# A change to a kernel

A Trainium2 kernel in Tile. Each change is traced through the code before it is run; then its result is given, and at the end why.

## The inputs

From the reference program:

~~~python
kernel_name = 'mk_adj_resnorm_d4_adj_512_239d31'
~~~

The reference program's inputs, by name, type and shape:

~~~text
x: float32 [3327, 512]
adj: int32 [3327, 3327]
L0_gnn_W: float32 [8, 512, 64]
L0_gnn_a1: float32 [8, 64]
L0_gnn_a2: float32 [8, 64]
L1_gnn_W_self: float32 [512, 512]
L1_gnn_b_self: float32 [512]
L1_gnn_W_nb: float32 [512, 512]
L1_gnn_b_nb: float32 [512]
L1_gnn_W_comb: float32 [1024, 512]
L1_gnn_b_comb: float32 [512]
L2_gnn_W_nb: float32 [512, 512]
L2_gnn_b_nb: float32 [512]
L2_gnn_W_line: float32 [512, 512]
L2_gnn_b_line: float32 [512]
L3_gnn_W: float32 [4, 128, 128]
L3_gnn_a: float32 [4, 256]
~~~

## The kernel

This version passes the check below. Parts that the changes do not touch are left out, as marked.

~~~python
from contextlib import ExitStack
import concourse.bass as bass
import concourse.tile as tile
from concourse import mybir
from concourse.masks import make_identity
from concourse._compat import with_exitstack
F32 = mybir.dt.float32
BF16 = mybir.dt.bfloat16
FP8 = mybir.dt.float8e4
F32R = mybir.dt.float32r
I32 = mybir.dt.int32
I8 = mybir.dt.int8
# ... lines 13 to 17 left out
AX = mybir.AxisListType
PSUM = bass.MemoryType.PSUM
DRAM = bass.MemoryType.DRAM
P = 128
BIG = 1e30
EPS = 1e-5
GAT_ALPHA = 0.2
# ... lines 25 to 48 left out
):
    nc = tc.nc
    N, D = x.shape
    NB = (N + P - 1) // P
    NP = NB * P
    LAST = N - (NB - 1) * P
    DC = D // P
    def row(src, n, rows=P):
        return bass.AP(tensor=src.tensor, offset=src.offset, ap=[[0, rows], [1, n]])
    const = ctx.enter_context(tc.tile_pool(name="const", bufs=1))
    dram = ctx.enter_context(tc.tile_pool(name="dram", bufs=1, space=DRAM))
    ident = const.tile([P, P], F32, name="ident")
# ... lines 61 to 67 left out
    ones = const.tile([P, 1], F32, name="ones")
# ... lines 69 to 76 left out
    deg = const.tile([P, NB], F32, name="deg")
# ... lines 78 to 107 left out
        mv = fin.tile([P, 2], F32, name="mv")
        nc.vector.bn_aggr(mv, st)
        rs = fin.tile([P, 1], F32, name="rs")
# ... lines 111 to 120 left out
        for c0 in range(0, n, P):
# ... lines 122 to 129 left out
        M = OUT + 1 if FUSED else OUT
        HM = H * M
        with ExitStack() as lay:
            keep = lay.enter_context(tc.tile_pool(name=lname + "keep", bufs=1))
# ... lines 134 to 144 left out
            with tc.tile_pool(name=lname + "pw", bufs=1) as wp, \
# ... lines 146 to 157 left out
                    pt = ps.tile([P, DC, P], F32, name="pt")
                    for c in range(DC):
                        nc.tensor.transpose(pt[:, c, :], xb[:, c * P:(c + 1) * P], ident)
                    xt = xp.tile([P, DC, P], F32, name="xt")
                    nc.scalar.copy(xt, pt)
                    pw = ps.tile([P, H, OUT], F32, name="pw")
                    pf = ps.tile([P, 2 * H], F32, name="pf")
# ... lines 165 to 218 left out
                    tc.tile_pool(name=lname + "sp", bufs=2, space=PSUM) as ps:
# ... lines 220 to 252 left out
                ps = pm.enter_context(tc.tile_pool(name=lname + "mp", bufs=2, space=PSUM))
# ... lines 254 to 267 left out
                        acc = ps.tile([P, 2, 512], F32, name="acc")
# ... lines 269 to 304 left out
                            pt = ps.tile([P, G, M], F32, name="pt", tag="tr")
# ... lines 306 to 323 left out
    def aggregate(lname, src, dst, edge, rrow, load_weights, dense):
        with ExitStack() as lay:
            one = lay.enter_context(tc.tile_pool(name=lname + "1", bufs=1))
            two = lay.enter_context(tc.tile_pool(name=lname + "2", bufs=2))
            three = lay.enter_context(tc.tile_pool(name=lname + "3", bufs=3))
            fin = lay.enter_context(tc.tile_pool(name=lname + "f", bufs=2))
            pa = lay.enter_context(tc.tile_pool(name=lname + "pa", bufs=1, space=PSUM))
            ps = lay.enter_context(tc.tile_pool(name=lname + "ps", bufs=2, space=PSUM))
# ... lines 332 to 335 left out
            for b0, nb in chunks(4):
                W = nb * P
# ... lines 338 to 341 left out
                acc = pa.tile([P, DC, 512], F32, name="acc")
# ... lines 343 to 349 left out
                at = two.tile([P, DC, 4 * P], F32, name="at")
                for c in range(DC):
                    nc.vector.tensor_mul(at[:, c, :W], acc[:, c, :W], rr[:, :W])
                xt = two.tile([P, DC, 4 * P], F32, name="xt")
                for c in range(DC):
                    pt = ps.tile([P, 512], F32, name="pt")
# ... lines 356 to 360 left out
        wt = one.tile([P, DC, D], F32, name=name)
# ... lines 362 to 364 left out
            pt = ps.tile([P, 512], F32, name="pt")
# ... lines 366 to 369 left out
    def l0_weights(wp, xp):
        H, _, OUT = l0_w.shape
# ... lines 372 to 375 left out
        for s, src in enumerate((l0_a1, l0_a2)):
# ... lines 377 to 384 left out
        wn = one.tile([P, DC, D], F32, name="wn")
# ... lines 386 to 388 left out
        bc = one.tile([P, D], F32, name="bc")
# ... lines 390 to 395 left out
    def l1_dense(one, fin, ps, weights, b0, nb, at, xt, xr, dst):
        ws, wn, wc, bc, bs = weights
        W = nb * P
# ... lines 399 to 401 left out
                pt = ps.tile([P, 512], F32, name="pt")
# ... lines 403 to 407 left out
            po = ps.tile([P, D], F32, name="po")
# ... lines 409 to 419 left out
        wn = transposed_weight(one, two, ps, l2_w_nb, "wn")
# ... lines 421 to 427 left out
        wn, wl, bn, bl = weights
# ... lines 429 to 431 left out
                po = ps.tile([P, D], F32, name="po")
# ... lines 433 to 444 left out
    def l3_weights(wp, xp):
        H, K, OUT = l3_w.shape
# ... lines 447 to 453 left out
        table = (((raw, r), (raw, i), (raw, j), (raw, k)),
# ... lines 455 to 466 left out
    gat("l3", xs_d[2], out, l3_w.shape[0], l3_w.shape[2], l3_weights, False)
HEAVY = ((0, 9, 1760, 120, 9, 3), (9, 18, 1792, 120, 9, 3), (18, 27, 1792, 120, 9, 3))
CAPS = (0, 2368, 1856, 1568, 1376, 1280, 1152, 1088, 1024, 992, 928, 896, 864, 832, 800, 768, 768, 736, 704,
        704, 672, 672, 672, 640, 640, 608)
SLOTS = (0, 48, 40, 40, 32, 32, 32, 32, 32) + (24,) * 17
# ... lines 472 to 485 stand in the diff
        self.cuts, self.room, self.K, self.rounds, self.at = cuts, room, K, rounds, at
        L = self.L = -(-room // P)
        self.idx = pool.tile([P, L], U32, name=f"idx{name}")
        self.dst = pool.tile([P, L], BF16, name=f"dst{name}")
        self.nmid = pool.tile([P, 1], F32, name=f"nmid{name}")
    def places(self, c):
        return min(P, self.room - c * P)
class Banks:
    def __init__(self, rest, **pools):
        self.rest, self.pools, self.shared = rest, pools, {}
    def tile(self, *args, **kw):
        tag = kw.pop("tag", kw["name"])
        tag = self.shared.get(tag, tag)
        return self.pools.get(tag, self.rest).tile(*args, tag=tag, **kw)
class Ring:
    def __init__(self, width, *tiles):
        self.parts = [t[:, :t.shape[1] // width * width].rearrange("p (n w) -> p n w", w=width) for t in tiles]
        self.part, self.at, self.live = 0, 0, []
    def ahead(self):
        left = self.parts[self.part].shape[1] - self.at
        return left if left > 1 else self.parts[(self.part + 1) % len(self.parts)].shape[1]
    def take(self, g):
        while self.at + g > self.parts[self.part].shape[1]:
            self.part, self.at = (self.part + 1) % len(self.parts), 0
        part, at = self.part, self.at
        self.at += g
        assert all(part != q or at + g <= a or a + n <= at for q, a, n in self.live)
        self.live.append((part, at, g))
        return self.parts[part][:, at:at + g, :]
    def done(self):
        self.live.pop(0)
class Stages:
    def __init__(self):
        self.live = []
    def add(self, stages):
        self.live.append(stages)
    def step(self):
        for stages in list(self.live):
            if next(stages, self) is self:
                self.live.remove(stages)
    def drain(self, between=lambda: None):
        while self.live:
            self.step()
            between()
@with_exitstack
def sparse_path(ctx, tc, flag_i, x, adj, l0_w, l0_a1, l0_a2, l1_w_self, l1_b_self, l1_w_nb, l1_b_nb,
                l1_w_comb, l1_b_comb, l2_w_nb, l2_b_nb, l2_w_line, l2_b_line, l3_w, l3_a, out):
    nc = tc.nc
    N, D = x.shape
    NB = (N + P - 1) // P
    NP = NB * P
    LAST = N - (NB - 1) * P
    DC = D // P
    HW = NP // 2
    assert LAST == P - 1 and NB % 2 == 0
    def row(src, n, rows=P):
        return bass.AP(tensor=src.tensor, offset=src.offset, ap=[[0, rows], [1, n]])
    def pool_in(lay, name, bufs=1, **kw):
        return lay.enter_context(tc.tile_pool(name=name, bufs=bufs, reuse_waits="tile", **kw))
    const = pool_in(ctx, "s_const")
    dram = ctx.enter_context(tc.tile_pool(name="s_dram", bufs=1, space=DRAM))
    keep = pool_in(ctx, "s_keep")
# ... lines 548 to 550 left out
        parts = HEAVY if b == 0 else ((0, SEGMENTS[b], CAPS[b], SLOTS[b], SEGMENTS[b], 1),)
        total = parts[-1][1]
        lists.append([])
        for q, (s0, s1, room, K, n, rounds) in enumerate(parts):
# ... lines 555 to 557 left out
    NL = sum(map(len, lists))
# ... lines 559 to 566 left out
    deg = keep.tile([P, NB], F32, name="deg")
# ... lines 568 to 570 left out
    def iota(name, n, dtype, step, base, mult, pool=const):
# ... lines 572 to 575 left out
    ident = const.tile([P, P], F32, name="s_ident")
# ... lines 577 to 579 left out
    ones = const.tile([P, P], F32, name="s_ones")
# ... lines 581 to 583 left out
    slot = iota("slot", KMAX, I16, 1, 0, 0)
# ... lines 585 to 591 left out
    before = const.tile([P, P], BF16, name="before")
# ... lines 593 to 596 left out
    step = const.tile([P, P], F32, name="step")
# ... lines 598 to 606 left out
    nc.gpsimd.memset(point5, 0.5)
    H0, _, OUT0 = l0_w.shape
    H3, _, OUT3 = l3_w.shape
    ROWS = N + 2
# ... lines 611 to 617 stand in the diff
    def store(dst_d, b, t, shift=0):
        for p0, p1 in rows_of(b):
            nc.sync.dma_start(dst_d[shift + b * P + p0:shift + b * P + p1, :], t[p0:p1])
    def load(t, src_d, b):
        if b == NB - 1:
            nc.gpsimd.memset(t[96:P, :], 0.0)
        for p0, p1 in rows_of(b):
            nc.sync.dma_start(t[p0:p1], src_d[b * P + p0:b * P + p1, :])
    def transposed(pool, ps, src, xsum=None, b=0):
        pt = ps.tile([P, DC, P], F32, name="pt", tag="tr")
        for c in range(DC):
            nc.tensor.transpose(pt[:, c, :], src[:, c * P:(c + 1) * P], ident)
        xt = pool.tile([P, DC, P], F32, name="xt")
# ... lines 631 to 639 left out
    def times(ps, xt, w):
        po = ps.tile([P, D], F32, name="po")
        for c in range(DC):
            nc.tensor.matmul(po, xt[:, c, :], w[:, c], start=c == 0, stop=c == DC - 1)
        return po
# ... lines 645 to 647 left out
        mv = fin.tile([P, 2], F32, name="mv")
# ... lines 649 to 651 left out
        for _ in range(AHEAD):
            yield
        rs = fin.tile([P, 1], F32, name="rs")
# ... lines 655 to 667 left out
        nc.scalar.activation(r0, r0, AF.Exp, scale=-0.5)
        yield
        return newton(fin, mv, r0)
    def newton(fin, mv, r0):
        rs = fin.tile([P, 1], F32, name="rs")
        nc.vector.scalar_tensor_tensor(rs, mv[:, 1:2], EPS, r0, ALU.add, ALU.mult)
        nc.vector.scalar_tensor_tensor(rs, rs, -0.5, r0, ALU.mult, ALU.mult)
        nc.vector.scalar_tensor_tensor(rs, rs, 1.5, r0, ALU.add, ALU.mult)
        return rs
    def pieces(t3, t, src=None):
        src = t if src is None else src
        nc.scalar.copy(t3[:, 0], src)
        yield
        nc.vector.tensor_sub(t, src, t3[:, 0])
        yield
# ... lines 683 to 692 stand in the diff
        nm = fin.tile([P, 1], F32, name="nm")
        nc.vector.scalar_tensor_tensor(nm, mv[:, 0:1], -1.0, rs, ALU.mult, ALU.mult)
        nc.scalar.activation(o, y, AF.Identity, bias=nm, scale=rs)
    def structure(big, mid, ps, m0):
# ... lines 697 to 708 left out
        def masks(b, ab):
# ... lines 710 to 717 left out
        for k, b in enumerate(order):
# ... lines 719 to 725 left out
                lone = mid.tile([P, 1], F32, name="lone")
                nc.vector.tensor_scalar(lone, deg[:, b:b + 1], 0.0, None, ALU.is_equal)
            for q, l in enumerate(lists[b]):
# ... lines 729 to 754 left out
                some = mid.tile([P, K], F32, name="some")
# ... lines 756 to 779 left out
                W = K + 2
# ... lines 781 to 806 left out
    def groups(ring, blocks=range(NB)):
# ... lines 808 to 827 left out
    def kept(sall, b, at, g):
        return None if sall is None or b == 0 else sall[:, first[b] + at:first[b] + at + g, :]
    def select(pool, which, c0, g, dtype=F32, s=None):
        kw = {} if s is None else dict(saturate=False)
        s = pool.tile([P, GROUP, P], dtype, name="sel") if s is None else s
        nc.vector.tensor_tensor(s[:, :g, :], lane1[:, None, :].to_broadcast([P, g, P]),
                                which[:, c0:c0 + g, None].to_broadcast([P, g, P]), ALU.is_equal, **kw)
        return s
    class Gat:
        def __init__(self, name, table, H, OUT, w, k):
            self.table, self.H, self.OUT, self.w, self.k = table, H, OUT, w, k
            self.M = OUT + 2
# ... lines 840 to 846 stand in the diff
                pw.append(ps.tile([P, self.w.shape[3]], F32, name="po"))
                for c in range(DC):
                    nc.tensor.matmul(pw[s], xt[:, c, :], self.w[:, c, s, :], start=c == 0, stop=c == DC - 1)
            return pw
# ... lines 851 to 857 stand in the diff
                nc.scalar.copy(self.fall[:, :2 * H, b].rearrange("p (k t h) -> p k t h", k=2, t=2)[:, :, s, :],
                               by_head[:, :, 0:OUT + 2:OUT + 1].rearrange("p h k -> p k h"))
            store(self.table, b, tb.rearrange("p h m -> p (h m)"), 2)
        def finish(self, pool, ps):
            H, OUT = self.H, self.OUT
            mean = pool.tile([1, H, self.M], F32, name="mean")
            xs = pool.tile([P, DC], F32, name="xs")
            nc.vector.tensor_reduce(xs, self.xsum, AX.X, ALU.add)
            pmean = ps.tile([1, D], F32, name="pmean", tag="po")
# ... lines 867 to 872 left out
            mx = pool.tile([P, n], F32, name="mx")
            f1, f2 = self.fall[:, :H, :], self.fall[:, H:2 * H, :]
# ... lines 875 to 880 left out
            pt = ps.tile([P, DC, P], F32, name="ptm", tag="tr")
            nc.tensor.transpose(pt[:n, 0, :], mx, ident)
            mc = pool.tile([n, 1], F32, name="mc")
            nc.vector.tensor_reduce(mc, pt[:n, 0, :], AX.X, ALU.max)
            dg = pool.tile([n, n], F32, name="dgm")
            nc.vector.tensor_scalar(dg, ident[:n, :n], mc, None, ALU.mult)
            pb = ps.tile([P, 512], F32, name="pb", tag="tr")
            nc.tensor.matmul(pb[:, :n], ones[:n, :], dg, start=True, stop=True)
            bc = pool.tile([P, n], F32, name="bc")
            nc.vector.tensor_copy(bc, pb[:, :n])
            nc.vector.tensor_copy(mean[:, :, OUT], bc[0:1, :H])
            nc.vector.tensor_scalar(mean[:, :, OUT + 1], bc[0:1, :H], GAT_ALPHA, None, ALU.mult)
# ... lines 893 to 899 stand in the diff
            u = self.fall[:, H:2 * H, :]
            v = self.fall[:, 2 * H:, :]
            nc.vector.tensor_sub(u, f1, sh)
            nc.vector.scalar_tensor_tensor(v, f1, GAT_ALPHA, sh, ALU.mult, ALU.subtract)
            for _ in pieces(self.own, self.fall[:, H:, :]):
                pass
            sp = pool.tile([P, H], F32, name="sp")
            nc.vector.tensor_add(sp, bc[:, :H], bc[:, H:2 * H])
            mxs = mx[:, 0:1]
            nc.vector.tensor_reduce(mxs, sp, AX.X, ALU.max)
# ... lines 910 to 980 stand in the diff
            H, OUT, M = self.H, self.OUT, self.M
            hh = H // 2
            G = gather(ring, self.table, l, c0, g)
            m = l.places(c0 + g - 1)
            for p0 in range(m, P, 32):
                nc.scalar.copy(G[p0:p0 + 32, g - 1].rearrange("p (h m) -> p h m", m=M)[:, :, OUT:],
                               zeros[p0:p0 + 32, :2 * H].rearrange("p (h s) -> p h s", s=2))
            far = sp.tile([P, GROUP * P], I16, name="far")
            nc.scalar.activation(far[:, :g * P], place[:, c0 * P:(c0 + g) * P], AF.Abs, bias=l.nmid, scale=2.0)
            yield
            have = kept(sall, b, at, g)
# ... lines 992 to 994 left out
            pg = pone.tile([P, 512], F32, name="pg")
# ... lines 996 to 1001 left out
            S = sp.tile([P, GROUP, P], F32, name="sel")
# ... lines 1003 to 1022 left out
            if at == 0:
                accs[b] = [pacc.tile([P, hh, M], F32, name="acc") for s in range(2)]
            for c in range(g):
                m = l.places(c0 + c)
                for s in range(2):
                    nc.tensor.matmul(accs[b][s], S[:m, c, :], G[:m, c, s * hh * M:(s + 1) * hh * M],
                                     start=at + c == 0, stop=at + c == chunks_of[b] - 1)
            ring.done()
            if at + g == chunks_of[b]:
                done(b, accs.pop(b))
        def summed(self, fin, acc, xb):
# ... lines 1034 to 1040 stand in the diff
            for s in range(2):
                for k in range(hh):
                    nc.scalar.activation(h[:, s, k], acc[s][:, k, :OUT], AF.Identity, scale=rden[:, s, k])
            hq = h.rearrange("p s h o -> p (s h o)")
            e = fin.tile([P, D], F32, name="e")
            nc.scalar.activation(e, hq, AF.Exp)
            yield
            nc.vector.scalar_tensor_tensor(hq, hq, 0.0, xb, ALU.max, ALU.add)
            nc.vector.scalar_tensor_tensor(e, e, 1.0, hq, ALU.min, ALU.add)
            mv = moments(fin, e)
            rs = yield from (rstd if self.k == 0 else power)(fin, mv)
            return e, mv, rs
    def by_heads(w, c, H):
        return w[:, c].rearrange("p s (h m) -> p s h m", h=H // 2)[:, :, :, 1:1 + D // H]
    def score_weights(w, tmp, a, H, OUT):
        hh = H // 2
# ... lines 1057 to 1065 left out
    row0 = wpool.tile([P, NB, P], FP8, name="row0")
    near0 = wpool.tile([P, NB, P], FP8, name="near0")
    xres = [wpool.tile([P, D], F32, name=f"xres{b}") for b in range(NB)]
    lay, listlay, wxlay = ExitStack(), ExitStack(), ExitStack()
    room = pool_in(ctx, "s_rows")
    rows = room.tile([P, RING], F32, name="gt", tag="ring")
    big = pool_in(listlay, "l0big")
    def lent(n, dtype=F32):
        nonlocal free
        at, free = free, free + n * mybir.dt.size(dtype) // 4
        return rows[:, at:free].bitcast(dtype)
    free = 0
# ... lines 1078 to 1080 left out
    wn = pool_in(lay, "l1wn", side="right").tile([P, DC, D], F32, name="wn1")
    work = Stages()
    with ExitStack() as pro:
# ... lines 1084 to 1088 left out
        ps = Banks(ps1, po=ps3, tr=ps2)
# ... lines 1090 to 1098 left out
        for s, src in enumerate((l0_a1, l0_a2)):
# ... lines 1100 to 1111 left out
        def fused_weights():
            wc = lent(2 * DC * D).rearrange("p (c o) -> p c o", o=D)
            nc.sync.dma_start(wc, l1_w_comb.rearrange("(c p) o -> p c o", p=P))
            bc = wp.tile([P, D], F32, name="bcomb")
# ... lines 1116 to 1120 left out
            for s, (src, o) in enumerate(((l1_w_self, wx), (l1_w_nb, wn))):
                for i in range(DC):
# ... lines 1123 to 1127 left out
                    po = times(ps, rt, wc[:, s * DC:(s + 1) * DC, :])
                    nc.scalar.copy(o[:, i, :], po)
            pb = ps.tile([P, D], F32, name="po")
            for k in range(2 * DC):
                bb = wp.tile([P, P], F32, name="bb", bufs=2)
                nc.vector.tensor_copy(bb, bs[:, k].to_broadcast([P, P]))
# ... lines 1134 to 1145 stand in the diff
            nc.vector.tensor_tensor_scan(so_far, m0, m0, 0.0, ALU.add, ALU.bypass)
            for o in (row0, near0):
                if o is near0:
                    nc.vector.scalar_tensor_tensor(near, so_far, KEEP, m0, ALU.is_le, ALU.mult)
                for c0 in range(0, NB, 8):
                    g = min(8, NB - c0)
                    yield
                    pt = banks.tile([P, 8, P], BF16, name="lp")
                    for c in range(g):
                        src = m0 if o is row0 else near
# ... lines 1156 to 1179 left out
    pools = (Ring(H0 * (OUT0 + 2), rows), pool_in(lay, "l0s", 2, side="right"),
             pool_in(lay, "l0pa", 4, space=PSUM), pool_in(lay, "l0p2", 2, space=PSUM))
    fin = pool_in(lay, "l0f", side="right")
    ps = pool_in(lay, "l0p1", 1, space=PSUM)
    banks.rest, banks.pools, banks.shared = ps, {}, dict(lp="tr", pv="po")
    accs, xin = {}, {}
    def layer0(b, acc):
        work.add(layer0_end(b, acc))
    def layer0_end(b, acc):
        yield
        x1 = xres[b]
        e, mv, rs = yield from g0.summed(fin, acc, x1)
        scaled_by_act(x1, e, fin, mv, rs)
# ... lines 1193 to 1200 stand in the diff
        yield
        zb = fin.tile([P, D], F32, name="tb")
        nc.scalar.copy(zb, times(ps, xt, wx))
        store(z1_d, b, zb)
    wn2 = None
    def transposed_weights():
        for src, o in ((l2_w_nb, wn2), (l2_w_line, wl2)):
            for k in range(DC):
# ... lines 1209 to 1212 left out
                pt = ps.tile([P, DC, P], F32, name="pt", tag="tr")
                for c in range(DC):
                    nc.tensor.transpose(pt[:, c, :], raw[:, c * P:(c + 1) * P], ident)
                nc.scalar.copy(o[:, :, k * P:(k + 1) * P], pt)
    w2lay = ExitStack()
    for k, item in enumerate(groups(pools[0], order)):
        while ready < order.index(item[0]):
            more()
        work.add(g0.group(item, pools, accs, layer0))
        work.step()
        more(2 if k % 8 == 0 else 1)
# ... lines 1224 to 1230 stand in the diff
            work.add(transposed_weights())
    work.drain()
    lay.close()
    ctx.enter_context(tc.manual_schedule())
    nc.vector.tensor_add(deg, half[:, 0, :], half[:, 1, :])
    nc.vector.tensor_scalar(rdeg, deg, 1.0, None, ALU.max)
# ... lines 1237 to 1240 left out
        for c0 in range(0, NB, GROUP):
            yield 0, None, c0, min(GROUP, NB - c0), c0
    def mixed():
        left, ahead = list(range(1, NB)), 0
        mean = sum(chunks_of[1:]) / len(left)
# ... lines 1246 to 1249 left out
    def mean_group(item, table, whole0, done, sall=None):
        b, l, c0, g, at = item
        n = NB if b == 0 else chunks_of[b]
        if b == 0:
            G = ring.take(g)
            for c in range(g):
                m = LAST if c0 + c == NB - 1 else P
                r0 = 2 + (c0 + c) * P
                nc.gpsimd.dma_start(G[:m, c, :], table[r0:r0 + m, :])
            yield
            S = sp.tile([P, GROUP, P], F32R, name="selr")
            nc.scalar.activation(S[:, :g], whole0[:, c0:c0 + g, :], AF.Identity)
# ... lines 1262 to 1284 stand in the diff
    ends = Stages()
    def both():
        work.step()
        ends.step()
    ring = Ring(2 * D, room.tile([P, RING], F32R, name="gm", tag="ring").bitcast(F32),
                aside.tile([P, MORE], F32R, name="gn", tag="aside").bitcast(F32))
    mlay = ExitStack()
    pacc = pool_in(mlay, "l1pa", 2, space=PSUM)
    left0 = [0]
    with ExitStack() as lay:
        fin = pool_in(lay, "l1f", 2)
        wp = pool_in(lay, "l2b")
        bn = wp.tile([P, D], F32, name="bn")
# ... lines 1298 to 1313 stand in the diff
            zb = xin.pop(b)
            y = fin.tile([P, D], F32, name="e")
            nc.vector.scalar_tensor_tensor(y, acc, rdeg[:, b:b + 1], zb, ALU.mult, ALU.add)
            nc.vector.tensor_add(y, y, bias1)
            nc.vector.scalar_tensor_tensor(y, y, 0.0, xres[b], ALU.max, ALU.add)
            mv = moments(fin, y)
            rs = yield from root(fin, mv)
            x2 = xres[b]
            scaled(x2, y, mv, rs)
            yield
            xt = transposed(xts, ps, x2)
            yield
            po = times(ps, xt, wn2)
# ... lines 1327 to 1345 stand in the diff
                nc.scalar.mul(y, acc0, rnear)
                yield
                nc.vector.scalar_tensor_tensor(y, y, SAGE_ALPHA, y, ALU.mult, ALU.max)
                nc.vector.tensor_add(xres[0], y, xres[0])
        def own_part(b, xt=None):
            yield
            if xt is None:
                xt = transposed(xts, ps, xres[b])
                yield
            po = times(ps, xt, wl2)
            yield
            xi = fin.tile([P, D], F32, name="xi")
            nc.vector.tensor_add(xi, po, bl)
            nc.vector.scalar_tensor_tensor(xi, xi, SAGE_ALPHA, xi, ALU.mult, ALU.max)
            nc.vector.tensor_add(xres[b], xi, xres[b])
        for items in (first_items(), groups(ring, range(1, NB))):
            for item in items:
                b, at = item[0], item[4]
# ... lines 1364 to 1370 stand in the diff
                both()
        while late or work.live or ends.live:
            if late and not work.live:
                ends.add(own_part(late.pop(0)))
# ... lines 1375 to 1385 stand in the diff
        def score_parts():
            Q = OUT3 // 4
            raw3 = wp.tile([P, H3, 4, Q], F32, name="raw3", tag="pr")
            nc.sync.dma_start(raw3.rearrange("p h s q -> p h (s q)"), l3_w.rearrange("h p o -> p h o"))
            a3 = wp.tile([P, 2, H3, OUT3], F32, name="a3")
            for s in range(2):
                nc.sync.dma_start(a3[:, s], bass.AP(tensor=l3_a.tensor, offset=l3_a.offset + s * OUT3,
                                                    ap=[[0, P], [2 * OUT3, H3], [1, OUT3]]))
            yield
            yield
            for c, parts in enumerate(((0, 1, 2, 3), (-1, 0, 3, -2), (-2, -3, 0, 1), (-3, 2, -1, 0))):
                yield
                for s, part in enumerate(parts):
                    o = by_heads(w3, c, H3)[:, :, :, s * Q:(s + 1) * Q]
                    src = raw3[:, :, abs(part), :].rearrange("p (s h) q -> p s h q", s=2)
# ... lines 1401 to 1408 left out
        def layer2_end(b, acc):
            yield
            y = xres[0]
            if b:
                y = fin.tile([P, D], F32, name="e")
                nc.scalar.mul(y, acc, rdeg[:, b:b + 1])
                yield
                nc.vector.scalar_tensor_tensor(y, y, SAGE_ALPHA, y, ALU.mult, ALU.max)
                nc.vector.tensor_add(y, y, xres[b])
            mv = moments(fin, y)
# ... lines 1419 to 1429 stand in the diff
            if left0 and weights not in ends.live:
                ends.add(layer2_end(left0.pop(), None))
        while work.live or ends.live:
            both()
        assert not left0
        rows = room.tile([P, RING], F32, name="gr", tag="ring")
        extra = aside.tile([P, MORE], F32, name="gx", tag="aside")
# ... lines 1437 to 1445 stand in the diff
            ends.add(layer3_end(b, acc))
        def layer3_end(b, acc):
            yield
            e, mv, rs = yield from g3.summed(fin, acc, xres[b])
            o = fin.tile([P, D], F32, name="o")
            scaled_by_act(o, e, fin, mv, rs)
            store(out, b, o)
        def verdict():
# ... lines 1454 to 1462 left out
            room = fin.tile([P, NL], F32, name="room")
# ... lines 1464 to 1467 left out
            nc.vector.tensor_tensor(bad[:, 1, :], bad[:, 1, :], room, ALU.is_gt)
            tot = fin.tile([P, 2], F32, name="tot")
            nc.vector.tensor_reduce(tot[:, 0:1], bad, AX.XY, ALU.add)
            nc.vector.tensor_reduce(tot[:, 1:2], spread, AX.X, ALU.add)
            nc.vector.tensor_add(tot[:, 0:1], tot[:, 0:1], tot[:, 1:2])
            yield
            pt = pools[3].tile([P, 512], F32, name="pg")
# ... lines 1475 to 1496 stand in the diff
@with_exitstack
def kernel_body(ctx: ExitStack, tc: tile.TileContext, *args):
    nc = tc.nc
    pool = ctx.enter_context(tc.tile_pool(name="flagp", bufs=1))
# ... lines 1501 to 1509 left out
def kernel(**inputs):
# ... lines 1511 to 1517 left out
    for name in _INS:
        a = _np.ascontiguousarray(inputs[name])
        arrays[f"in_{name}_dram"] = a
        args.append(nc.dram_tensor(f"in_{name}_dram", a.shape, _mybir.dt.from_np(a.dtype), kind="ExternalInput").ap())
    for i, (shape, dtype) in enumerate(_OUTS):
        dt = _mybir.dt.from_np(_np.dtype(dtype))
        args.append(nc.dram_tensor(f"out_{i}_dram", shape, dt, kind="ExternalOutput").ap())
# ... lines 1525 to 1529 left out
~~~

## The check

Each version is built for the chip and then run in the instruction-level simulator with its race detector on. The run must end, and the outputs must be finite and agree with the reference within bounds. A version can fail by a data race, a semaphore race, a deadlock, NaN or inf, wrong values, a read of memory that it has not written, or a refusal by the build. The simulator fills memory that was never written with NaN and refuses most reads of bytes that still belong to an earlier tile. Tile gives a tile its slot at its first write; tiles of one tag take their slots in the order in which the code first writes them, while other ready work may be reordered; a deadlock over slots is found when the kernel is built.

## Change 1, to the kernel above

~~~diff
--- before.py
+++ after.py
@@ -472,14 +472,13 @@
 SEGMENTS = (0, 16, 12, 10, 9, 8, 8, 8, 7, 7, 7, 7, 7, 6, 6, 6, 6, 6, 6, 6, 6, 6, 6, 6, 6, 6)
 GROUP = 4
 SPAN = 10
-LATE = 10
-DENSE0 = 12
-DENSE = 2
+LATE = (16, 17, 18, 19, 20, 21, 22, 23)
 AHEAD = 2
 LATE0 = 16
+EARLY = 4
 FIRST = 3
 RING = 22 * 528
-MORE = 4096
+MORE = 3072
 RANGE = 60.0
 class EdgeList:
     def __init__(self, pool, name, cuts, room, K, rounds, at):
@@ -611,7 +610,7 @@
     t0_d = dram.tile([ROWS, H0 * (OUT0 + 2)], F32, name="t0_d")
     t1_d = dram.tile([ROWS, 2 * D], F32, name="t1_d")
     z1_d = dram.tile([NP, D], F32, name="z1_d")
-    t2_d = dram.tile([ROWS, 2 * D], F32, name="t2_d")
+    t2_d = dram.tile([ROWS, 3 * D], BF16, name="t2_d")
     t3_d = dram.tile([ROWS, H3 * (OUT3 + 2)], F32, name="t3_d")
     def rows_of(b):
         return [(0, P)] if b < NB - 1 else [(0, 112), (112, LAST)]
@@ -683,10 +682,6 @@
         nc.scalar.copy(t3[:, 1], t)
         yield
         nc.vector.tensor_sub(t3[:, 2], t, t3[:, 1])
-    def halves(t2, src):
-        nc.scalar.copy(t2[:, 0], src)
-        yield
-        nc.vector.tensor_sub(t2[:, 1], src, t2[:, 0].bitcast(F32))
     def scaled(o, y, mv, rs):
         nc.vector.tensor_scalar(o, y, mv[:, 0:1], rs, ALU.subtract, ALU.mult)
     def scaled_by_act(o, y, fin, mv, rs):
@@ -840,7 +835,7 @@
             self.fall = keep.tile([P, 3 * H, NB], F32, name=name + "fall")
             self.own = keep.tile([P, 3, 2 * H, NB], BF16, name=name + "own")
             self.xsum = keep.tile([P, DC, NB], F32, name=name + "xsum")
-            self.up, self.low = [keep.tile([P, H, NB], F32, name=name + x) for x in ("up", "low")] if k else (None,) * 2
+            self.opened, self.free = False, True
         def products(self, ps, xt):
             pw = []
             for s in range(2):
@@ -851,7 +846,7 @@
         def write(self, b, pool, pw):
             H, OUT = self.H, self.OUT
             hh = H // 2
-            tb = pool.tile([P, H, self.M], F32, name="tg")
+            tb = pool.tile([P, H, self.M], F32, name="tg", **({} if self.k == 0 else dict(bufs=1)))
             for s in range(2):
                 by_head = pw[s].rearrange("p (h m) -> p h m", h=hh)
                 nc.scalar.copy(tb[:, s * hh:(s + 1) * hh, :], by_head[:, :, 1:])
@@ -893,7 +888,8 @@
             for r in range(2):
                 nc.sync.dma_start(self.table[r:r + 1, :], mean.rearrange("p h m -> p (h m)"))
             if self.k:
-                wide = self.factors(pool, bc, f2)
+                wide = self.reach(pool, bc)
+                self.close_first(pool, ps, mean)
             sh = pool.tile([P, H, NB], F32, name="sh")
             nc.vector.tensor_tensor(sh, f1, bc[:, :H, None].to_broadcast([P, H, NB]), ALU.add)
             nc.vector.scalar_tensor_tensor(sh, sh, GAT_ALPHA, sh, ALU.mult, ALU.max)
@@ -910,71 +906,95 @@
             if self.k:
                 nc.vector.tensor_tensor(mxs, mxs, wide, ALU.max)
             nc.vector.tensor_scalar(spread[:, self.k:self.k + 1], mxs, RANGE, None, ALU.is_gt)
-        def factors(self, pool, bc, f2):
+        def most(self, pool, f1, f2):
             H = self.H
             far = pool.tile([P, H], F32, name="farz")
-            nc.vector.tensor_add(far, bc[:, :H], bc[:, 2 * H:3 * H])
-            most = pool.tile([P, 4], F32, name="most")
+            nc.vector.tensor_add(far, f1, f2)
+            most = pool.tile([P, 2], F32, name="most", bufs=3)
             nc.vector.tensor_reduce(most[:, 0:1], far, AX.X, ALU.max)
-            nc.vector.tensor_reduce(most[:, 1:3], bc[:, :2 * H].rearrange("p (s h) -> p s h", s=2), AX.X, ALU.max)
-            nc.vector.tensor_reduce(most[:, 3:4], bc[:, 2 * H:], AX.X, ALU.max)
+            nc.vector.tensor_reduce(most[:, 1:2], f2, AX.X, ALU.max)
             nc.vector.tensor_scalar(most[:, 0:1], most[:, 0:1], 0.0, 1.0 - GAT_ALPHA, ALU.max, ALU.mult)
             nc.vector.scalar_tensor_tensor(most[:, 0:1], most[:, 1:2], GAT_ALPHA, most[:, 0:1], ALU.mult, ALU.add)
-            nc.vector.tensor_scalar(self.up, f2, most[:, 0:1], None, ALU.subtract)
-            nc.vector.tensor_scalar(self.low, f2, GAT_ALPHA, most[:, 0:1], ALU.mult, ALU.subtract)
-            for t in (self.up, self.low):
-                nc.scalar.activation(t, t, AF.Exp)
+            return most[:, 0:1]
+        def reach(self, pool, bc):
+            H = self.H
+            most = self.most(pool, bc[:, 2 * H:3 * H], bc[:, :H])
             wide = pool.tile([P, 1], F32, name="wide")
-            nc.vector.scalar_tensor_tensor(wide, most[:, 2:3], GAT_ALPHA, most[:, 0:1], ALU.mult, ALU.add)
-            nc.vector.scalar_tensor_tensor(wide, most[:, 3:4], 1.0 - GAT_ALPHA, wide, ALU.mult, ALU.add)
+            ends = pool.tile([P, 2], F32, name="endsz")
+            nc.vector.tensor_reduce(ends[:, 0:1], bc[:, H:2 * H], AX.X, ALU.max)
+            nc.vector.tensor_reduce(ends[:, 1:2], bc[:, 2 * H:], AX.X, ALU.max)
+            nc.vector.scalar_tensor_tensor(wide, most, 2.0, self.nmost, ALU.mult, ALU.add)
+            nc.vector.scalar_tensor_tensor(wide, ends[:, 0:1], GAT_ALPHA, wide, ALU.mult, ALU.add)
+            nc.vector.scalar_tensor_tensor(wide, ends[:, 1:2], 1.0 - GAT_ALPHA, wide, ALU.mult, ALU.add)
             return wide
-        def first_block(self, pool, ps, pacc, mp, none, done, room):
-            H, OUT, M = self.H, self.OUT, self.M
+        def open_first(self, pool, ps, pacc):
+            H, OUT = self.H, self.OUT
             hh = H // 2
-            dg = pool.tile([P, H, P], F32, name="wt")
+            pt = ps.tile([P, DC, P], F32, name="ptm", tag="tr")
+            mx = pool.tile([P, 2 * H], F32, name="mx0")
+            nc.vector.tensor_copy(mx, self.fall[:, :2 * H, 0])
+            nc.tensor.transpose(pt[:2 * H, 0, :], mx, ident)
+            yield
+            mc = pool.tile([2 * H, 1], F32, name="mc0")
+            nc.vector.tensor_reduce(mc, pt[:2 * H, 0, :], AX.X, ALU.max)
+            dg = pool.tile([2 * H, 2 * H], F32, name="dg0")
+            nc.vector.tensor_scalar(dg, ident[:2 * H, :2 * H], mc, None, ALU.mult)
+            pb = ps.tile([P, 512], F32, name="pb", tag="tr")
+            nc.tensor.matmul(pb[:, :2 * H], ones[:2 * H, :], dg, start=True, stop=True)
+            yield
+            bc = pool.tile([P, 2 * H], F32, name="bc0")
+            nc.vector.tensor_copy(bc, pb[:, :2 * H])
+            self.nmost = pool.tile([P, 1], F32, name="nmost", bufs=1)
+            nc.vector.tensor_scalar(self.nmost, self.most(pool, bc[:, :H], bc[:, H:]), -1.0, None, ALU.mult)
+            yield
+            wt = pool.tile([P, H, P], F32, name="wt")
             for h in range(H):
-                nc.vector.tensor_scalar(dg[:, h, :], ident, self.fall[:, h, 0:1], None, ALU.mult)
-            pf = ps.tile([P, H * P], F32, name="pf", tag="pg")
-            nc.tensor.matmul(pf, ones, dg.rearrange("p h i -> p (h i)"), start=True, stop=True)
-            f1 = pool.tile([P, H, P], F32, name="f1b", bufs=1)
-            nc.scalar.activation(f1, pf.rearrange("p (h i) -> p h i", i=P), AF.Exp, scale=1.0 - GAT_ALPHA)
-            pl = ps.tile([P, H * P], F32, name="pl", tag="pg")
-            nc.tensor.matmul(pl[0:1, :P], none, ident, start=True, stop=True)
-            lone = pool.tile([P, H, P], F32, name="wt")[0:1, 0, :]
+                nc.vector.tensor_scalar(wt[:, h, :], ident, self.fall[:, h, 0:1], None, ALU.mult)
+            pf = ps.tile([P, H * P], F32, name="pf", tag="tr")
+            nc.tensor.matmul(pf, ones, wt.rearrange("p h i -> p (h i)"), start=True, stop=True)
+            yield
+            self.f1b = pool.tile([P, H, P], F32, name="f1b", bufs=1)
+            nc.scalar.activation(self.f1b, pf.rearrange("p (h i) -> p h i", i=P), AF.Exp, scale=1.0 - GAT_ALPHA)
+            none = pool.tile([1, 2, hh, OUT + 1], F32, name="nil", tag="wt")
+            nc.vector.memset(none, 0.0)
+            self.acc = [pacc.tile([P, hh, OUT + 1], F32, name=f"acc0{s}") for s in range(2)]
+            for s in range(2):
+                nc.tensor.matmul(self.acc[s], ones[0:1, :], none[:, s], start=True, stop=False)
+            self.opened = True
+        def first_block(self, b, pool, pw, G):
+            H, OUT = self.H, self.OUT
+            hh = H // 2
+            m = LAST if b == NB - 1 else P
+            ul = pool.tile([P, H, 2], F32, name="ul")
+            for s in range(2):
+                by_head = pw[s].rearrange("p (h m) -> p h m", h=hh)
+                nc.scalar.activation(ul[:, s * hh:(s + 1) * hh, :], by_head[:, :, OUT + 1:], AF.Exp, bias=self.nmost)
+                nc.scalar.copy(G[:, s * hh:(s + 1) * hh, :OUT], by_head[:, :, 1:OUT + 1])
+            mask = pool.tile([P, P], F32, name="mk", bufs=1)
+            nc.scalar.activation(mask, row0[:, b, :], AF.Identity)
+            self.free = True
+            yield
+            wt = pool.tile([P, H, P], F32, name="wt")
+            for h in range(H):
+                nc.vector.tensor_scalar(wt[:m, h, :], self.f1b[:m, h, :], ul[:m, h, 0:1], ul[:m, h, 1:2],
+                                        ALU.mult, ALU.max)
+            nc.vector.tensor_mul(wt[:m], wt[:m], mask[:m, None, :].to_broadcast([m, H, P]))
+            yield
+            for h in range(H):
+                nc.tensor.matmul(self.acc[h // hh][:, h % hh, :], wt[:m, h, :], G[:m, h, :], start=False, stop=False)
+        def close_first(self, pool, ps, mean):
+            H, OUT = self.H, self.OUT
+            hh = H // 2
+            nl = pool.tile([P, 1], F32, name="nl")
+            nc.vector.tensor_scalar(nl, deg[:, 0:1], 0.0, None, ALU.is_equal)
+            pl = ps.tile([P, 512], F32, name="pl", tag="tr")
+            nc.tensor.matmul(pl[0:1, :P], nl, ident, start=True, stop=True)
+            lone = pool.tile([1, P], F32, name="lone")
             nc.scalar.copy(lone, pl[0:1, :P])
-            held = [t.rearrange("p (h m) -> p h m", m=M) for t in
-                    (room[:, q * H * M:(q + 1) * H * M] for q in range(GROUP))]
-            G = held[-1]
-            nc.sync.dma_start(G[0:1].rearrange("p h m -> p (h m)"), self.table[0:1, :])
-            nc.scalar.copy(G[0:1, :, OUT], ones[0:1, :H])
-            acc = [pacc.tile([P, hh, M], F32, name="acc") for s in range(2)]
+            G = self.spare[0]
+            nc.scalar.copy(G[0:1, :, :OUT], mean[:, :, :OUT])
             for s in range(2):
-                nc.tensor.matmul(acc[s], lone, G[0:1, s * hh:(s + 1) * hh, :], start=True, stop=False)
-            masks = [None]
-            def unit(c):
-                m = LAST if c == NB - 1 else P
-                G = held[c % GROUP]
-                nc.sync.dma_start(G[:m].rearrange("p h m -> p (h m)"), self.table[2 + c * P:2 + c * P + m, :])
-                yield
-                if c % 4 == 0:
-                    masks[0] = mp.tile([P, 4, P], F32, name="mk")
-                    n = min(4, NB - c)
-                    nc.scalar.activation(masks[0][:, :n, :], row0[:, c:c + n, :], AF.Identity)
-                mask = masks[0]
-                wt = pool.tile([P, H, P], F32, name="wt")
-                for h in range(H):
-                    nc.vector.tensor_scalar(wt[:m, h, :], f1[:m, h, :], self.up[:m, h, c:c + 1],
-                                            self.low[:m, h, c:c + 1], ALU.mult, ALU.max)
-                nc.vector.tensor_mul(wt[:m], wt[:m], mask[:m, c % 4, None, :].to_broadcast([m, H, P]))
-                nc.scalar.copy(G[:m, :, OUT], ones[:m, :H])
-                yield
-                for h in range(H):
-                    nc.tensor.matmul(acc[h // hh][:, h % hh, :OUT + 1], wt[:m, h, :], G[:m, h, :OUT + 1],
-                                     start=False, stop=h % hh == hh - 1 and c == NB - 1)
-                if c == NB - 1:
-                    done(0, acc)
-            for c in range(NB):
-                yield unit(c)
+                nc.tensor.matmul(self.acc[s], lone, G[0:1, s * hh:(s + 1) * hh, :], start=False, stop=True)
         def group(self, item, pools, accs, done, sall=None):
             b, l, c0, g, at = item
             ring, sp, pacc, pone = pools
@@ -1034,7 +1054,7 @@
             H, OUT = self.H, self.OUT
             hh = H // 2
             rden = fin.tile([P, 2, hh, 1], F32, name="rden")
-            h = fin.tile([P, 2, hh, OUT], F32, name="h")
+            h = fin.tile([P, 2, hh, OUT], F32, name="h", tag="wt")
             for s in range(2):
                 nc.vector.tensor_scalar(rden[:, s], acc[s][:, :, OUT:OUT + 1], 1e-30, None, ALU.max)
             nc.vector.reciprocal(rden, rden)
@@ -1134,12 +1154,13 @@
                 nc.tensor.matmul(pb, bb, wc[:, k, :], start=k == 0, stop=k == 2 * DC - 1)
             nc.vector.tensor_add(bias1, pb, bc)
         def first_rows():
-            blank = lent(D)
-            nc.gpsimd.memset(blank, 0.0)
-            for t in (t1_d, t2_d):
-                for r in range(2):
-                    for k in range(2):
-                        nc.sync.dma_start(t[r:r + 1, k * D:(k + 1) * D], blank[0:1, :])
+            zeros16 = lent(3 * D, BF16)
+            nc.gpsimd.memset(zeros16, 0.0)
+            zero = zeros16[0:1, :]
+            for r in range(2):
+                for k in range(2):
+                    nc.sync.dma_start(t1_d[r:r + 1, k * D:(k + 1) * D], zeros16[0:1, :2 * D].bitcast(F32))
+                nc.sync.dma_start(t2_d[r:r + 1, :], zero)
             so_far = lent(NP, I16)
             nc.gpsimd.memset(rows[:, free:], 0.0)
             near = so_far.bitcast(BF16)
@@ -1193,8 +1214,9 @@
         xt = transposed(fin, ps, x1)
         yield
         t2 = fin.tile([P, 2, D], F32R, name="t2", bufs=2)
-        for _ in halves(t2, times(ps, xt, wn)):
-            pass
+        po = times(ps, xt, wn)
+        nc.scalar.copy(t2[:, 0], po)
+        nc.vector.tensor_sub(t2[:, 1], po, t2[:, 0].bitcast(F32))
         store(t1_d, b, t2.bitcast(F32).rearrange("p s d -> p (s d)"), 2)
         if b >= NB - LATE0:
             return
@@ -1224,7 +1246,6 @@
         if ready == NB - 1 and wn2 is None:
             listlay.close()
             aside = pool_in(ctx, "s_more")
-            sp = pool_in(ctx, "s_sel", 3)
             wp = pool_in(w2lay, "l2w")
             wn2 = wp.tile([P, DC, D], F32, name="wn2")
             wl2 = wp.tile([P, DC, D], F32, name="wl2")
@@ -1262,23 +1283,26 @@
         else:
             G = gather(ring, table, l, c0, g)
             yield
-            if sall is not None:
-                have = select(sp, l.dst, c0, g, BF16, kept(sall, b, at, g))
-                yield
-            S = sp.tile([P, GROUP, P], F32R, name="selr")
             if sall is None:
+                S = sp.tile([P, GROUP, P], F32R, name="selr")
                 nc.vector.tensor_tensor(S[:, :g], lane1[:, None, :].to_broadcast([P, g, P]),
                                         l.dst[:, c0:c0 + g, None].to_broadcast([P, g, P]), ALU.is_equal)
             else:
-                nc.scalar.activation(S[:, :g], have, AF.Identity)
+                S = select(sp, l.dst, c0, g, BF16, kept(sall, b, at, g))
+                if l.places(c0 + g - 1) < P:
+                    few = sp.tile([P, P], BF16, name="few")
+                    nc.scalar.activation(few, S[:, g - 1], AF.Identity)
         yield
         if at == 0:
             accs[b] = pacc.tile([P, D], F32, name="acc")
         for c in range(g):
             m = l.places(c0 + c) if b else LAST if c0 + c == NB - 1 else P
-            for k in range(2):
-                nc.tensor.matmul(accs[b], S[:m, c, :], G[:m, c, k * D:(k + 1) * D].bitcast(F32R),
-                                 start=at + c + k == 0, stop=k == 1 and at + c == n - 1)
+            chosen = few[:m] if b and sall and m < P else S[:m, c, :]
+            parts = G[:m, c, :] if sall else G[:m, c, :].bitcast(F32R)
+            top = parts.shape[1] // D - 1
+            for k in range(top + 1):
+                nc.tensor.matmul(accs[b], chosen, parts[:, k * D:(k + 1) * D],
+                                 start=at + c + k == 0, stop=k == top and at + c == n - 1)
         ring.done()
         if at + g == n:
             done(b, accs.pop(b))
@@ -1298,16 +1322,21 @@
         nc.sync.dma_start(bn, row(l2_b_nb, D))
         bl = wp.tile([P, D], F32, name="bl")
         nc.sync.dma_start(bl, row(l2_b_line, D))
+        sp = pool_in(lay, "l1s", 3)
         ps = pool_in(lay, "l1ps", 2, space=PSUM)
+        acc0 = pool_in(lay, "l1p0", space=PSUM).tile([P, D], F32, name="acc0")
         xts = pool_in(lay, "l1xt", 3)
-        acc0 = pool_in(lay, "l1p0", space=PSUM).tile([P, D], F32, name="acc0")
-        early, late = list(range(NB - LATE0, NB)), []
+        early, late = list(range(NB - LATE0, NB - LATE0 + EARLY)), []
         def self_part(b):
             yield
             xt = transposed(xts, ps, xres[b])
             yield
-            zb = fin.tile([P, D], F32, name="tb")
+            zb = xin.get(b)
+            if zb is None:
+                zb = fin.tile([P, D], F32, name="tb")
             nc.scalar.copy(zb, times(ps, xt, wx))
+            if b in xin:
+                return
             store(z1_d, b, zb)
         def layer1_end(b, acc):
             yield
@@ -1327,19 +1356,17 @@
             yield
             tb = fin.tile([P, D], F32, name="tb")
             nc.vector.tensor_add(tb, po, bn)
-            t2 = fin.tile([P, 2, D], F32R, name="t2", bufs=1)
-            if b < NB - LATE:
+            t3 = fin.tile([P, 3, D], BF16, name="t3")
+            if b not in LATE:
                 ends.add(own_part(b, xt))
             else:
                 late.append(b)
-            yield from halves(t2, tb)
-            store(t2_d, b, t2.bitcast(F32).rearrange("p s d -> p (s d)"), 2)
-            S = fin.tile([P, P], F32R, name="nearr")
-            nc.scalar.activation(S, near0[:, b, :], AF.Identity)
+            yield from pieces(t3, tb)
+            store(t2_d, b, t3.rearrange("p s d -> p (s d)"), 2)
             yield
             m = LAST if b == NB - 1 else P
-            for k in range(2):
-                nc.tensor.matmul(acc0, S[:m], t2[:m, k], start=b + k == 0, stop=b == NB - 1 and k == 1)
+            for k in range(3):
+                nc.tensor.matmul(acc0, near0[:m, b, :], t3[:m, k], start=b + k == 0, stop=b == NB - 1 and k == 2)
             if b == NB - 1:
                 yield
                 y = fin.tile([P, D], F32, name="e")
@@ -1364,7 +1391,10 @@
                 if at == 0:
                     assert b not in early
                     xin[b] = fin.tile([P, D], F32, name="zb", bufs=3)
-                    load(xin[b], z1_d, b)
+                    if b < NB - LATE0 + EARLY:
+                        load(xin[b], z1_d, b)
+                    else:
+                        ends.add(self_part(b))
                 work.add(mean_group(item, t1_d, row0, lambda b, acc: ends.add(layer1_end(b, acc))))
                 if early:
                     ends.add(self_part(early.pop(0)))
@@ -1375,11 +1405,14 @@
             both()
     w2lay.close()
     wxlay.close()
+    ring = Ring(3 * D, room.tile([P, RING], F32, name="gl", tag="ring").bitcast(BF16),
+                aside.tile([P, MORE], F32, name="gk", tag="aside").bitcast(BF16))
     sall = pool_in(ctx, "s_all").tile([P, first[NB], P], FP8, name="sall")
     with ExitStack() as lay:
         fin = pool_in(lay, "l2f", 2)
-        ps4 = pool_in(lay, "l2p4", 4, space=PSUM)
-        ps = Banks(pool_in(lay, "l2p2", 2, space=PSUM), po=ps4)
+        sp = pool_in(lay, "l2s", 1)
+        ps = pool_in(lay, "l2p2", 2, space=PSUM)
+        pacc0 = pool_in(lay, "l2p0", space=PSUM)
         wp = pool_in(lay, "l3w")
         w3 = wp.tile([P, DC, 2, (D + 3 * H3) // 2], F32, name="w3")
         g3 = Gat("g3", t3_d, H3, OUT3, w3, 1)
@@ -1419,11 +1452,28 @@
             rs = yield from root(fin, mv)
             scaled(xres[b], y, mv, rs)
             yield
+            while b and not (g3.opened and g3.spare and g3.free):
+                yield
+            g3.free = False
+            G = g3.spare.pop(0)
             xt = transposed(fin, ps, xres[b], g3.xsum, b)
             yield
             pw = g3.products(ps, xt)
             yield
             g3.write(b, fin, pw)
+            if b == 0:
+                yield from g3.open_first(fin, ps, pacc0)
+            yield from g3.first_block(b, fin, pw, G)
+            g3.spare.append(G)
+        def layer3_end(b, acc):
+            yield
+            e, mv, rs = yield from g3.summed(fin, acc, xres[b])
+            o = fin.tile([P, D], F32, name="o", tag="e")
+            scaled_by_act(o, e, fin, mv, rs)
+            store(out, b, o)
+        g3.spare = [fin.tile([P, H3, OUT3 + 1], F32, name="g2", bufs=2) for _ in range(2)]
+        for t in g3.spare:
+            nc.vector.memset(t[:, :, OUT3:], 1.0)
         for item in groups(ring, mixed()):
             work.add(mean_group(item, t2_d, None, lambda b, acc: ends.add(layer2_end(b, acc)), sall))
             both()
@@ -1437,9 +1487,12 @@
         for t in (rows, extra):
             nc.gpsimd.memset(t, 0.0)
         g3.finish(fin, ps)
+        end0 = layer3_end(0, g3.acc)
+        for _ in end0:
+            pass
     mlay.close()
     with ExitStack() as lay:
-        pools = (Ring(H3 * (OUT3 + 2), rows, extra[:, :MORE - GROUP * H3 * (OUT3 + 2)]), pool_in(lay, "l3s", 3),
+        pools = (Ring(H3 * (OUT3 + 2), rows, extra), pool_in(lay, "l3s", 3),
                  pool_in(lay, "l3pa", 4, space=PSUM), pool_in(lay, "l3p1", 3, space=PSUM))
         fin = pool_in(lay, "l3f", 2)
         def layer3(b, acc):
@@ -1475,22 +1528,9 @@
             nc.tensor.matmul(pt[0:1, 0:1], tot[:, 0:1], ones[:, 0:1], start=True, stop=True)
             nc.vector.tensor_copy(flag_i, pt[0:1, 0:1])
         nc.scalar.preload_act_table_set("natural_log_exp_and_others")
-        nl = fin.tile([P, 1], F32, name="nl")
-        nc.vector.tensor_scalar(nl, deg[:, 0:1], 0.0, None, ALU.is_equal)
-        units = g3.first_block(pool_in(lay, "l3d", 2), pools[3], pools[2], pool_in(lay, "l3pm", 1, space=PSUM),
-                               nl, layer3, extra[:, MORE - GROUP * H3 * (OUT3 + 2):])
-        dense = Stages()
-        def steps(n):
-            for _ in range(n):
-                unit = next(units, None)
-                if unit is not None:
-                    dense.add(unit)
-                dense.step()
         ends.add(verdict())
-        steps(DENSE0)
         for item in groups(pools[0], range(1, NB)):
             work.add(g3.group(item, pools, accs, layer3, sall))
-            steps(DENSE)
             both()
         while work.live or ends.live:
             both()
~~~

### Trace

1. The diff, hunk by hunk.
- Constants: LATE becomes a tuple, EARLY=4 is new, MORE goes from 4096 to 3072, DENSE0 and DENSE go.
- t2_d becomes [ROWS, 3*D] BF16. `halves` is removed.
- Gat: up/low go; `opened` and `free` arrive. Tile "tg" gets bufs=1 for k=1.
- finish/reach/open_first/first_block/close_first: block 0 of layer 3 is accumulated during layer 2, in two `pacc0` banks.
- summed: h takes tag "wt". first_rows: BF16 zeros serve t1_d and t2_d.
- mean_group: FP8 selection, `few`, and two or three parts. Pool `sp` becomes l1s, then l2s.
- layer1: `self_part` may write zb straight into SBUF; t3 holds three BF16 pieces; near0 is used directly.
- layer2_end: gated by spare/free/opened. Block 0's layer3_end runs before mlay closes. The dense units of layer 3 go.

2. Ring sizes. SEGMENTS has 26 entries, so NB=26; LAST=127; D=512. RING=22*528=11616. In layer 1 the width is 1024, giving 11 and 3 places. `first_items` asks for g=4 while the second part has only 3. Does `take` trip its assert? Item 1 gets 0..4 and item 2 gets 4..8. For item 3, 8+4>11, then 4>3, so it wraps to 0..4. An item takes in iteration k and reaches `ring.done()` in k+2. Stages steps the oldest first, so item 1 is popped before item 3 takes. Only item 2 is live, at 4..8, and the assert holds. The last item has g=2 and takes 8..10; one place is left, so `ahead` gives 3 and the next take lands in part 1.

3. Layer 2 ring: 23232//1536=15 and 6144//1536=4 places. Layer 3: 11616//520=22 and 3072//520=5. All hold GROUP=4. Tiles gl/gk follow gm/gn under the same tags after the layer 1 loop drains.

4. mean_group operands. For layer 2, `parts` is BF16 with 1536 columns, so top=2 and three matmuls run into one [P,512] bank; start holds at at+c+k==0 and stop at k==2 of the last chunk. In layer 1 the parts are F32R with top=1, as before. Is `few` bound when used? m<P occurs only for a list's last chunk, which is c=g-1 of that group, exactly where `few` is written. With bufs=1, item k-1's matmul precedes item k's write in one step. `mixed()` starts from range(1, NB), so `kept` returns a slice and never None. The FP8 stationary operand against BF16 moving data involves no fp32 side; the Trainium skill does not say that this pair is barred. `if sall` relies on a tile's truth value, which the printed lines do not define.

5. t3 in layer 1, bufs 2. `pieces` yields three times. With i the step that writes tb: copy at i, subtract i+1, copy i+2, subtract and store i+3, matmul i+4. Blocks of five to seven chunks need at least two items, so ends are at least two steps apart. A third t3 is first written at i+4, and the oldest generator's matmul is issued earlier in that step. tb ends at i+3. Two slots suffice for both.

6. zb without DRAM. Blocks 10..13 still go through `early` and z1_d. For b>=14, `self_part(b)` is added at iteration k, transposes at k+1 and copies into `xin[b]` at k+2. The last of at least two items finishes at k+3 or later, and `layer1_end` pops at k+4. The write precedes the pop, and xres[b] is read before `scaled` overwrites it. Row 127 of block 25 was a memset zero and is now a computed product; that row is not stored, and near0[:m] has m=127.

7. xts, bufs 3. A layer 1 xt lives until `own_part` uses it, four steps later; at spacing 2, three may be live at once for an instant. `self_part` adds one for a step. With an even number of yields in `root`, the order within a step is c's write, a's last use, then the new self xt: three at most. With an odd number, four could overlap in code order around blocks 12..15 at spacing 2. `root` is left out. Blocks 16..23 are in LATE and hold no xt across own_part, which thins the overlap. This remains a slot risk, not a finding.

8. PSUM totals. Layer 1: pacc 2, ps two tags times 2, acc0 1, seven banks. Layer 2: pacc 2, ps "tr" and "po" 4, acc00 and acc01 2, eight banks exactly. pmean, ptm, pb, pf and pl all reuse tr or po. pw takes both "po" slots; can a second block take them early? `g3.free` is set only after ul, G and mask have been issued in first_block, so no.

9. The gate. Can it spin for ever? Block 0 skips the `while b and ...`, runs open_first, sets opened, then free. Other blocks wait without tiles: y ended at `scaled`. Block 0 starts once `weights` has left ends, and many items remain for that. Two waiting blocks in one step: the first sets free False and the second stays. Spare has two tiles; one returns two steps after free.

10. Accumulation. The Trainium skill's PSUM page says a first_mm matmul clears the bits of its bank, so later heads must not start again. Here the nil matmul with start=True covers all hh*129=258 columns, then every head uses start=False, and close_first adds with stop=True. No second start enters the bank. Column OUT of G is 1.0 from the memset over OUT3:, and first_block writes only :OUT, so the denominator survives.

11. Values. pw has 262 columns: two heads of 131. Columns OUT+1: are two wide, matching ul [P,H,2], which takes the place of the old up and low. nmost is minus block 0's bound; it scales numerator and denominator alike. `reach` adds 2*most+nmost to the range test. mean is written before `close_first` reads it, and `reach` reads bc before fall is overwritten. nmost and f1b are bufs=1 and written once.

12. Tags: nil is 516 floats on one partition under "wt", and h is 512. In end0, o takes tag "e" with two slots: e and o. `layer3_end` is called while fin is l2f, and mlay and pacc0 are still open or just used; g3.acc is read before the `with` closes. zeros16[0:1, :2*D] bitcast gives D floats, right for t1_d. t2_d rows get 3*D BF16.

13. Space: MORE shrinks by 4 KiB and sp drops to small tiles, while G spares, wt and f1b grow; the total cannot be formed.

14. Weighing: no printed line yields a certain fault. The first possible one is a slot deadlock over xts (step 7), then a build refusal from space or a type rule. The riskiest new access is the shared acc0s bank filled across layer 2; the full-width `start=True` nil matmul closes it. The forecast is a pass.

Verdict before the run: it passes the check (chance of passing: 70 in 100).

### Result

The version passed the check. It also gave the right result on a Trainium2 chip.

## Why change 1 passed

A near version deadlocked:

~~~text
DeadlockException: Deadlock detected!
Tile xt_11519 (needed by I-11520, InstActivation from kernel.py::635) is waiting for a slot of tag 'xt' (without tag= or offset=, a tile's tag is its name) of pool 'l2f' (bufs=2); all of that tag's slots are held by xt_11341, xt_11429.
If the tiles on a line above must be live at the same time, raise bufs= for their tag or give some of them another tag.
  line 1563, in kernel: with _tile.TileContext(nc) as tc:
~~~

From that version to this one:

~~~diff
--- before.py
+++ after.py
@@ -836,5 +836,5 @@
             self.own = keep.tile([P, 3, 2 * H, NB], BF16, name=name + "own")
             self.xsum = keep.tile([P, DC, NB], F32, name=name + "xsum")
-            self.opened = False
+            self.opened, self.free = False, True
         def products(self, ps, xt):
             pw = []
@@ -973,4 +973,5 @@
             mask = pool.tile([P, P], F32, name="mk", bufs=1)
             nc.scalar.activation(mask, row0[:, b, :], AF.Identity)
+            self.free = True
             yield
             wt = pool.tile([P, H, P], F32, name="wt")
@@ -1452,9 +1453,10 @@
             scaled(xres[b], y, mv, rs)
             yield
+            while b and not (g3.opened and g3.spare and g3.free):
+                yield
+            g3.free = False
+            G = g3.spare.pop(0)
             xt = transposed(fin, ps, xres[b], g3.xsum, b)
             yield
-            while b and not (g3.opened and g3.spare):
-                yield
-            G = g3.spare.pop(0)
             pw = g3.products(ps, xt)
             yield
~~~

The place most easily broken is the wait of layer 3's block parts inside `layer2_end`. `fin = pool_in(lay, "l2f", 2)` gives tag `xt` two slots, and `transposed(fin, ps, xres[b], g3.xsum, b)` takes one. An `xt` is freed only after `g3.products(ps, xt)`.

Here `while b and not (g3.opened and g3.spare and g3.free):` stands above `transposed`, so a waiting block holds no `xt`. `g3.opened` starts False, so block 0, which skips the loop, goes first. Then `g3.free = False` lets one block in at a time, until `self.free = True` follows the reads of `pw` in `first_block`.

The near version transposed first and looped afterwards, without `free`. Blocks could park in the loop with their `xt` written and the reading `products` not yet written. The message shows that end: `xt_11519` waits for tag `xt` of pool `l2f` (bufs=2), held by `xt_11341` and `xt_11429`. Which blocks these are is not named; likely two parked blocks, ahead of block 0 or of another waiting block.

The deciding rule comes from the message and the code: tiles live at once in a tag may not exceed its bufs, so parts that wait for later-written code must not together hold every slot that another part has to take first. The near version was refused at build, so it has no program to run on a chip.

The trace in hindsight. The forecast was right. Step 9 decided it: "Other blocks wait without tiles", followed by the `free` test that admits one block at a time. It did not name `xt` of `l2f` as the two-slot tag at stake, and step 14 ranked the accumulation in `pacc0` above this gate.



The pass settles step 7's doubt over `xts` slots, step 13's unformed space total, and step 4's two doubts, the FP8 selection beside BF16 parts and `if sall`. Step 7 rested on the left-out `root`, and step 5's spacing of ends on the left-out body of `groups`.

To carry over. When a generator stage gains a wait for a flag that another stage sets, list the pool tiles it has already written but not finished reading at that point. If several such stages can wait together, compare their number with the tag's bufs, or put the wait before the first write.
